# A change to a kernel

A Trainium2 kernel in raw Bass. Each change is traced through the code before it is run; then its result is given, and at the end why.

## The inputs

The reference program's inputs, by name, type and shape:

~~~text
L0_attn_a_x: float32 [4, 1024, 128]
L0_attn_a_w_in: float32 [128, 128]
L0_attn_a_w_x: float32 [128, 96]
L0_attn_a_w_dt: float32 [64, 128]
L0_attn_a_b_dt: float32 [128]
L0_attn_a_A_log: float32 [128, 16]
L0_attn_a_Dp: float32 [128]
L0_attn_b_w_in: float32 [128, 384]
L0_attn_b_b_in: float32 [384]
L0_attn_b_w_conv: float32 [384, 1, 3]
L0_attn_b_b_conv: float32 [384]
L0_attn_b_w1: float32 [3, 64]
L0_attn_b_b1: float32 [64]
L0_attn_b_w2: float32 [64, 64]
L0_attn_b_b2: float32 [64]
L0_attn_b_w3: float32 [64, 128]
L0_attn_b_filt_bias: float32 [128]
L0_attn_b_w_out: float32 [128, 128]
L0_attn_b_b_out: float32 [128]
L0_ffn_Wr: float32 [128, 8]
L0_ffn_br: float32 [8]
L0_ffn_W1: float32 [8, 128, 128]
L0_ffn_b1: float32 [8, 128]
L0_ffn_W2: float32 [8, 128, 128]
L0_ffn_b2: float32 [8, 128]
~~~

## The kernel

This version passes the check below. Parts that the changes do not touch are left out, as marked.

~~~python
from contextlib import ExitStack
import numpy as np
import concourse.bass as bass
from concourse import mybir
F32 = mybir.dt.float32
BF16 = mybir.dt.bfloat16
I32 = mybir.dt.int32
ALU = mybir.AluOpType
ACT = mybir.ActivationFunctionType
AX = mybir.AxisListType.X
P = 128
BATCH, SEQ, D = 4, 1024, 128
TOKENS = BATCH * SEQ
TILES = TOKENS // P
BT = SEQ // P
HALF = SEQ // 2
HT = HALF // P
STATES = 16
RANK = 64
GROUP = P // STATES
GROUPS = D // GROUP
PARTS = 3
QUARTER = 32
QG = QUARTER // GROUP
EXPERTS = 8
# ... lines 26 to 29 left out
EPS = 1e-5
WIDE = D + 1
ZEROED = 16 * (3 * BATCH + 1)
C_ID, C_FLIP, C_TRI = 0, P, 2 * P
C_SEL = 3 * P
C_RED = C_SEL + QG * P
C_RANK = C_RED + QG * QUARTER
# ... lines 37 to 39 left out
def constant_table():
# ... lines 41 to 45 left out
    for s in range(QG):
        for part in range(PARTS):
            for p in range(P):
                t[part * QUARTER + s * GROUP + p % GROUP, C_SEL + s * P + p] = 1.0
    for s in range(QG):
        t[r, C_RED + s * QUARTER + s * GROUP + r % GROUP] = 1.0
# ... lines 52 to 55 left out
CREDIT = 2 * GROUPS
# ... lines 57 to 85 left out
def need(eng, sem, count):
    eng.wait_ge(sem, count + CREDIT)
def alone(plan, eng, name):
    eng.sem_inc(plan.passed[name], 1)
def bank(ps, i, n=1):
    return ps[:, i * HALF:(i + n) * HALF]
def build(nc, t):
    with ExitStack() as ctx:
        ps = ctx.enter_context(nc.psum_tensor("ps", [P, 8 * HALF], F32))
        plan = Plan(nc, ctx, ctx)
        m = {"x": plan.sb("x", [P, TOKENS]),
# ... lines 97 to 99 left out
             "stats": plan.sb("stats", [P, BT, 6]), "moments": plan.sb("moments", [P, BT, 2]),
             "spread": plan.sb("spread", [P, 3, TILES]), "neg_mean": plan.sb("neg_mean", [P, 3, TILES]),
# ... lines 102 to 106 left out
        with ExitStack() as early:
            plan.memory = early
            m["zeroed"] = plan.dma_sem("zeroed")
            m["skip"], m["skip_in"] = plan.sb("skip", [P, 1]), plan.dma_sem("skip_in")
# ... lines 111 to 116 left out
def project(plan, ps, m, t):
# ... lines 118 to 120 left out
    m["states"] = states = sb("states", [P, GROUPS * SEQ])
    exp_z, sp_all = states[:, GROUPS * SEQ - 2 * TOKENS:GROUPS * SEQ - TOKENS], states[:, GROUPS * SEQ - TOKENS:]
# ... lines 123 to 129 left out
    stats, moments = sb("in_stats", [P, 2, HT, 6]), sb("in_moments", [P, 2, HT, 2])
    spread, rstd = sb("in_spread", [P, 2, HT]), sb("in_rstd", [P, 2, HT])
# ... lines 132 to 135 left out
    a_p = sb("a_p", [P, GROUPS])
    m["scale_p"], m["bias_p"] = scale_p, bias_p = sb("scale_p", [P, GROUPS]), sb("bias_p", [P, GROUPS])
    m["sel"], m["red"] = sb("sel", [P, QG * P], BF16), sb("red", [P, QG * QUARTER])
    part, rest = sb("part", [P, PARTS * SEQ], BF16), sb("rest", [P, SEQ])
    dtu = sb("dtu", [P, SEQ])
    m["stack"] = stack = sb("stack", [PARTS * QUARTER, QUARTER // GROUP, TOKENS], BF16)
# ... lines 142 to 154 left out
    def _(sp):
# ... lines 156 to 160 left out
        sp.dma_start(m["skip"][:, :], t["a_Dp"].rearrange("(d o) -> d o", o=1)).then_inc(m["skip_in"], 16)
# ... lines 162 to 167 left out
        for b in range(BATCH):
# ... lines 169 to 172 left out
            for a in range(PARTS):
                sp.dma_start(stack[a * QUARTER:(a + 1) * QUARTER, :, b * SEQ:(b + 1) * SEQ],
                             m["steps"][:, (b * PARTS + a) * SEQ:(b * PARTS + a + 1) * SEQ].rearrange(
                                 "(q r) s -> r q s", r=QUARTER)).then_inc(stacked[b], 16)
# ... lines 177 to 181 left out
    def _(pool):
# ... lines 183 to 186 left out
        def remainder(b):
# ... lines 188 to 190 left out
            pool.tensor_tensor(rest[:, :], sp_all[:, bass.ds(b * SEQ, SEQ)], part[:, 0:SEQ], ALU.subtract).then_inc(rest_done, 1)
        def deviation(b):
            for q in range(2):
                need(pool, moments_done, b * 2 + (q + 1))
                pool.tensor_tensor(rstd[:, q, :], spread[:, q, :], m["neg_half"][:, 0:HT], ALU.pow).then_inc(rstd_done, 1)
        deviation(0)
        deviation(1)
        with pool.Fori(1, BATCH - 1) as b:
            for q in range(2):
                need(pool, moments_done, b * 2 + (q + 3))
                pool.tensor_tensor(rstd[:, q, :], spread[:, q, :], m["neg_half"][:, 0:HT], ALU.pow).then_inc(rstd_done, 1)
# ... lines 202 to 206 left out
    def _(act):
# ... lines 208 to 216 left out
        act.copy(w_low[:, :], ps[0:RANK, HALF:HALF + D])
        act.copy(w_b[:, :], ps[:, 2 * HALF:2 * HALF + P])
        act.copy(w_c[:, :], ps[:, 3 * HALF:3 * HALF + P]).then_inc(fold_done, 1)
        need(act, fold_psum, 3)
        act.copy(w_z[:, :], ps[:, 4 * HALF:4 * HALF + D]).then_inc(fold_done, 1)
        def logarithm(b):
            need(act, exp_done, b * 2 + 2)
            cols = bass.ds(b * SEQ, SEQ)
            act.activation(exp_z[:, cols], exp_z[:, cols], ACT.Ln, bias=1.0).then_inc(ln_done, 1)
        def first_part(b):
            need(act, sp_done, b + 1)
            need(act, parts_free, b)
            act.copy(part[:, 0:SEQ], sp_all[:, bass.ds(b * SEQ, SEQ)]).then_inc(hi_done, 1)
# ... lines 230 to 232 left out
        def tokens(b):
            for q in range(2):
                need(act, xt_psum, b * 2 + (q + 1))
                need(act, c_psum, b * 2 + q - 1)
                act.copy(xn_t[:, q, :], bank(ps, q)).then_inc(xt_ready, 1)
        def projections(b, q):
            cols = bass.ds(b * SEQ + q * HALF, HALF)
            need(act, z_psum, b * 2 + (q + 1))
            act.activation(abs_z[:, q, :], bank(ps, 2), ACT.Abs, bias=b_dt[:, 0:1]).then_inc(abs_done, 1)
            need(act, u_psum, b * 2 + (q + 1))
            act.copy(u[:, cols], bank(ps, 3)).then_inc(u_taken, 1)
            need(act, b_psum, b * 2 + (q + 1))
            act.copy(inp[:, cols], bank(ps, 4)).then_inc(b_taken, 1)
            need(act, c_psum, b * 2 + (q + 1))
            act.copy(c_rows[:, cols], bank(ps, 5)).then_inc(c_taken, 1)
        def exponentials(b):
            for q in range(2):
                need(act, abs_done, b * 2 + (q + 1))
                act.activation(exp_z[:, bass.ds(b * SEQ + q * HALF, HALF)], abs_z[:, q, :], ACT.Exp,
# ... lines 252 to 271 left out
    def _(dve):
        def statistics_of(b, q):
            for i in range(HT):
                dve.bn_stats(stats[:, q, i, :], x[:, bass.ds(b * SEQ + (q * HT + i) * D, D)])
            dve.drain()
            for i in range(HT):
                dve.bn_aggr(moments[:, q, i, :], stats[:, q, i, :])
            dve.drain()
            dve.tensor_scalar(spread[:, q, :], moments[:, q, :, 1], EPS, None, ALU.add).then_inc(moments_done, 1)
        def normalize(b, q):
            need(dve, rstd_done, b * 2 + (q + 1))
            need(dve, xt_psum, b * 2 + q - 1)
            for i in range(HT):
                last = dve.tensor_scalar(xn[:, q, i * D:(i + 1) * D], x[:, bass.ds(b * SEQ + (q * HT + i) * D, D)],
                                         moments[:, q, i, 0:1], rstd[:, q, i:i + 1], ALU.subtract, ALU.mult)
            last.then_inc(xn_ready, 1)
        def positive(b, q):
            need(dve, abs_done, b * 2 + (q + 1))
            dve.tensor_scalar(sp_all[:, bass.ds(b * SEQ + q * HALF, HALF)], bank(ps, 2), b_dt[:, 0:1], 0.0,
                              ALU.add, ALU.max).then_inc(z_taken, 1)
        def softplus(b):
            cols = bass.ds(b * SEQ, SEQ)
            dve.drain()
            need(dve, ln_done, b + 1)
            dve.tensor_tensor(sp_all[:, cols], sp_all[:, cols], exp_z[:, cols], ALU.add).then_inc(sp_done, 1)
        def step_times_u(b):
            cols = bass.ds(b * SEQ, SEQ)
            dve.drain()
            need(dve, q_psum, b)
            need(dve, u_taken, b * 2 + 2)
            dve.scalar_tensor_tensor(out=dtu[:, :], in0=sp_all[:, cols], scalar=DT_MIN / (DT_MAX - DT_MIN), in1=u[:, cols],
                                     op0=ALU.add, op1=ALU.mult).then_inc(dtu_done, 1)
# ... lines 304 to 306 left out
        def input_rows(b):
            cols = bass.ds(b * SEQ, SEQ)
            need(dve, q_psum, b + 1)
            dve.tensor_tensor(inp[:, cols], inp[:, cols], bank(ps, 6, 2), ALU.mult).then_inc(inp_done, 1)
# ... lines 311 to 317 left out
        dve.tensor_copy(m["sel"][:, :], const[:, C_SEL:C_SEL + QG * P])
        dve.tensor_copy(m["red"][:, :], const[:, C_RED:C_RED + QG * QUARTER])
        dve.wait_ge(x_in[1], 16)
        dve.wait_ge(weights_in, 16 * 4)
        for q in range(2):
            statistics_of(1, q)
            positive(0, q)
            normalize(1, q)
        need(dve, a_exp, 1)
        dve.tensor_scalar(a_neg[:, :], a_neg[:, :], -1.0, None, ALU.mult)
        dve.tensor_scalar(scale_p[:, :], a_p[:, :], -(DT_MAX - DT_MIN), None, ALU.mult)
        dve.tensor_scalar(bias_p[:, :], a_p[:, :], -DT_MIN, None, ALU.mult)
        dve.drain()
        rep = a_neg[:, :].rearrange("p (n o) -> p n o", o=1).broadcast_to([P, STATES, GROUP])
        dve.tensor_scalar(a_range[:, :].rearrange("p (n j) -> p n j", j=GROUP), rep, DT_MAX - DT_MIN, None,
                          ALU.mult).then_inc(a_made, 1)
        dve.wait_ge(x_in[2], 16)
        dve.wait_ge(x_in[3], 16)
        with dve.Fori(1, BATCH - 1) as b:
            statistics_of(b + 1, 0)
            softplus(b - 1)
            positive(b, 0)
            step_times_u(b - 1)
            normalize(b + 1, 0)
            statistics_of(b + 1, 1)
            positive(b, 1)
            normalize(b + 1, 1)
            third_part(b - 1)
            input_rows(b - 1)
        softplus(BATCH - 2)
        step_times_u(BATCH - 2)
        positive(BATCH - 1, 0)
        positive(BATCH - 1, 1)
        third_part(BATCH - 2)
        input_rows(BATCH - 2)
        softplus(BATCH - 1)
        step_times_u(BATCH - 1)
        third_part(BATCH - 1)
        input_rows(BATCH - 1)
    @plan.on("tensor")
    def _(pe):
        pe.wait_ge(ident_in, 16)
        pe.wait_ge(weights_in, 16 * 4)
        pe.transpose(ps[:, 0:D], w_in[:, :], ident).then_inc(fold_psum, 1)
        need(pe, fold_done, 1)
        rep = lambda a: a.rearrange("p (n o) -> p n o", o=1).broadcast_to([P, STATES, GROUP])
        pe.matmul(ps[0:RANK, HALF:HALF + D], w_x[:, 0:RANK], w_in_t[:, :], start=True, stop=True)
        pe.matmul(ps[:, 2 * HALF:2 * HALF + P], w_in_t[:, :], rep(w_x[:, RANK:RANK + STATES]), start=True, stop=True)
        pe.matmul(ps[:, 3 * HALF:3 * HALF + P], w_in_t[:, :], rep(w_x[:, RANK + STATES:]), start=True,
                  stop=True).then_inc(fold_psum, 1)
        need(pe, fold_done, 2)
        pe.matmul(ps[:, 4 * HALF:4 * HALF + D], w_low[:, :], w_dt[:, :], start=True, stop=True).then_inc(fold_psum, 1)
        need(pe, fold_done, 3)
        def transpose(b, q):
            need(pe, xn_ready, b * 2 + (q + 1))
            need(pe, xt_ready, b * 2 + q - 1)
            for i in range(HT):
                last = pe.transpose(ps[:, q * HALF + i * P:q * HALF + (i + 1) * P], xn[:, q, i * D:(i + 1) * D], ident)
            last.then_inc(xt_psum, 1)
        def products(b, q):
            need(pe, xt_ready, b * 2 + (q + 1))
            for w, at, full, taken in ((w_z, 2, z_psum, z_taken), (w_in, 3, u_psum, u_taken),
                                       (w_b, 4, b_psum, b_taken), (w_c, 5, c_psum, c_taken)):
                need(pe, taken, b * 2 + q)
                pe.matmul(bank(ps, at), w[:, :], xn_t[:, q, :], start=True, stop=True).then_inc(full, 1)
        def step_products(b):
            need(pe, dtu_done, b + 1)
            need(pe, inp_done, b)
            for q in range(2):
                last = pe.matmul(bank(ps, 6 + q), a_range[:, :], dtu[:, q * HALF:(q + 1) * HALF], start=True, stop=True)
            last.then_inc(q_psum, 1)
        for q in range(2):
            transpose(0, q)
        for q in range(2):
            products(0, q)
        with pe.Fori(1, BATCH) as b:
            for q in range(2):
                transpose(b, q)
            products(b, 0)
            step_products(b - 1)
            products(b, 1)
        step_products(BATCH - 1)
ON_DVE = (2, 5, 8, 11, 14)
SLOTS = [u % 3 for u in range(GROUPS - 1)] + [1]
# ... lines 402 to 407 stand in the diff
        j -= 1
    return j
def upto(u, on_dve):
    mine = [v for v in range(GROUPS) if (v in ON_DVE) == on_dve]
    return (u // GROUPS) * len(mine) + sum(1 for v in mine if v <= u % GROUPS)
def scan(plan, ps, m, t):
    x, const, u_all = m["x"], m["const"], m["u"]
    inp, c_rows, sel, red, stack = m["inp"], m["c_rows"], m["sel"], m["red"], m["stack"]
    ident = const[:, C_ID:C_ID + P]
    h = m["states"]
    y_t = m["scratch"][:, 0:SEQ]
    skip, skip_in = m["skip"], m["skip_in"]
    warm = plan.sb("warm", [P, 1])
    dt_psum, summed, y_psum = plan.sems("tensor", "dt_psum summed y_psum")
    decay_ready = plan.sem("scalar", "decay_ready")
    scanned, prod_dve, y_taken, x_added = plan.sems("vector", "scanned prod_dve y_taken x_added")
    prod_pool = plan.sem("gpsimd", "prod_pool")
    n_dve, n_pool = len(ON_DVE), GROUPS - len(ON_DVE)
    group = lambda u: QG * (u % QUARTERS) + u // QUARTERS
    slot = lambda u: bank(ps, 2 * SLOTS[u], 2)
    def need_products(eng, b, u):
        need(eng, prod_dve, b * n_dve + upto(u, True))
        need(eng, prod_pool, b * n_pool + upto(u, False))
    @plan.on("tensor")
    def _(pe):
        def broadcast(b, u):
            need(pe, scanned, b * GROUPS + before(u, lambda v: SLOTS[v] == SLOTS[u]) + 1)
            g = group(u)
            for q in range(2):
# ... lines 437 to 466 stand in the diff
                row(0, False)
# ... lines 468 to 476 stand in the diff
        with act.Fori(0, BATCH) as b:
            for u in range(GROUPS):
                need(act, dt_psum, b * GROUPS + (u + 1))
                act.activation(slot(u), slot(u), ACT.Exp, scale=m["scale_p"][:, group(u):group(u) + 1],
                               bias=m["bias_p"][:, group(u):group(u) + 1]).then_inc(decay_ready, 1)
    def multiply(eng, done, b, u):
        need(eng, scanned, b * GROUPS + (u + 1))
        if eng is plan.nc.gpsimd:
            alone(plan, eng, "gpsimd")
        eng.tensor_tensor(h[:, u * SEQ:(u + 1) * SEQ], h[:, u * SEQ:(u + 1) * SEQ], c_rows[:, bass.ds(b * SEQ, SEQ)],
                          ALU.mult).then_inc(done, 1)
# ... lines 488 to 520 stand in the diff
            for u in range(GROUPS):
                if u not in ON_DVE:
                    multiply(pool, prod_pool, b, u)
def late_memory(plan, m, t):
    sb = plan.sb
    for name, shape, dt in (
            ("w_r", [P, EXPERTS], F32), ("b_r", [P, EXPERTS], F32), ("b1", [P, EXPERTS], F32), ("b2", [P, EXPERTS * D], F32),
            ("rx", [P, 2, SEQ], F32), ("rx_t", [P, 2, SEQ], F32), ("gated", [P, 2, BT, WIDE], F32), ("back", [P, BATCH, SEQ], F32),
            ("logit", [P, BT, EXPERTS], F32), ("top", [P, BT], F32), ("below", [P, 2, BT, EXPERTS], F32),
            ("prob", [P, 2, BT, EXPERTS], F32), ("ranked", [P, BT, EXPERTS], F32), ("first", [P, 2, BT], F32),
            ("onehot", [P, 2, BT, EXPERTS], BF16), ("own", [P, EXPERTS], F32), ("prior", [P, 2, EXPERTS], BF16),
            ("total", [P, BT], F32), ("gate", [P, 2, BT], F32), ("cum", [P, BT, EXPERTS], F32), ("pos", [P, BT], F32),
            ("kept", [P, BT], F32), ("inside", [P, BT], F32), ("row", [P, BT], F32), ("offset", [P, BT], F32),
            ("weight", [P, TILES], F32), ("put", [P, 2, BT], I32),
            ("e_w1", [P, 4, D], F32), ("e_w2", [P, 4, D], F32), ("home", [P, EXPERTS, HT], I32), ("unfilled", [P, 2, HT], F32), ("rows", [P, 4, HT, WIDE], F32), ("rows_t", [P, 2, HALF], F32),
            ("hidden", [P, 2, HALF], F32), ("reply", [P, EXPERTS, HALF], F32)):
        m[name] = sb(name, shape, dt)
    m["router_in"] = plan.dma_sem("router_in")
    @plan.on("sync")
    def _(sp):
        for dst, src in ((m["w_r"], t["f_Wr"]), (m["b_r"], t["f_br"].rearrange("(o e) -> o e", o=1).broadcast_to([P, EXPERTS])),
# ... lines 542 to 557 stand in the diff
                       ALU.pow).then_inc(chained, 1)
    need(pool, chained, count)
    return pool.tensor_tensor(m["shift"][:, use, tiles], m["neg_mean"][:, use, tiles], m["rstd"][:, use, tiles], ALU.mult)
class Router:
    TRANSPOSED, LOGITS, COUNTS = 0, 6, 7
    def __init__(self, plan, ps, m, tr):
        self.plan, self.ps, self.m, self.tr = plan, ps, m, tr
        self.moments = plan.sem("vector", "r_moments")
        self.rstd = plan.sem("gpsimd", "r_rstd")
        self.exp, self.gated = plan.sems("scalar", "r_exp r_gated")
        self.logit_psum, self.count_psum = plan.sems("tensor", "r_logit_psum r_count_psum")
        self.normal, self.logit_read, self.below, self.hot, self.gate, self.placed = plan.sems(
            "vector", "r_normal r_logit_read r_below r_hot r_gate r_placed")
        self.put_done = [plan.dma_sem(f"put{b}") for b in range(BATCH)]
    def scattered(self, n):
        return self.put_done[n % BATCH], (n // BATCH + 1) * 16 * BT
    def normalize(self, dve, n):
        m, use = self.m, 0 if n < BATCH else 2
        need(dve, self.rstd, 1 if n < BATCH else n - BATCH + 2)
        need(dve, self.tr.full, self.tr.at("r", n - 2))
        need(dve, self.gated, (n - 1) * BT)
        for i in range(BT):
            tile = n % BATCH * BT + i
            dve.tensor_scalar(m["rx"][:, n % 2, i * D:(i + 1) * D], m["x"][:, tile * D:(tile + 1) * D],
                              m["rstd"][:, use, tile:tile + 1], m["shift"][:, use, tile:tile + 1],
                              ALU.mult, ALU.add).then_inc(self.normal, 1)
    def transpose(self, pe, n):
        self.tr.transpose(pe, "r", n, self.m["rx"][:, n % 2, :], self.normal, n * BT + 1)
    def copy(self, act, n):
        need(act, self.logit_psum, n - 1)
        self.tr.copy(act, "r", n, self.m["rx_t"][:, n % 2, :])
    def logits(self, pe, n):
        self.tr.need_copy(pe, "r", n)
        need(pe, self.logit_read, n)
        for i in range(BT):
            last = pe.matmul(self.ps[:, self.LOGITS * HALF + i * EXPERTS:self.LOGITS * HALF + (i + 1) * EXPERTS],
                             self.m["rx_t"][:, n % 2, i * P:(i + 1) * P], self.m["w_r"][:, :], start=True, stop=True)
        last.then_inc(self.logit_psum, 1)
    def choose(self, dve, n):
        m, q = self.m, n % 2
        wide = lambda a: a.rearrange("p (i o) -> p i o", o=1).broadcast_to([P, BT, EXPERTS])
        same = lambda a: a.rearrange("p (o e) -> p o e", o=1).broadcast_to([P, BT, EXPERTS])
        rank = same(m["const"][:, C_RANK:C_RANK + EXPERTS])
        need(dve, self.logit_psum, n + 1)
        dve.tensor_tensor(m["logit"][:, :, :], bank(self.ps, self.LOGITS)[:, 0:BT * EXPERTS].rearrange("p (i e) -> p i e", e=EXPERTS),
                          same(m["b_r"][:, :]), ALU.add).then_inc(self.logit_read, 1)
        dve.drain()
        dve.tensor_reduce(m["top"][:, :], m["logit"][:, :, :], AX, ALU.max)
        dve.drain()
        need(dve, self.exp, n - 1)
        dve.tensor_tensor(m["below"][:, q, :, :], m["logit"][:, :, :], wide(m["top"][:, :]), ALU.subtract).then_inc(self.below, 1)
        dve.drain()
        dve.scalar_tensor_tensor(out=m["ranked"][:, :, :], in0=m["below"][:, q, :, :], scalar=0.0, in1=rank,
                                 op0=ALU.is_equal, op1=ALU.mult)
        dve.drain()
        dve.tensor_reduce(m["first"][:, q, :], m["ranked"][:, :, :], AX, ALU.max)
        dve.drain()
        need(dve, self.count_psum, n - 1)
        dve.tensor_tensor(m["onehot"][:, q, :, :], wide(m["first"][:, q, :]), rank, ALU.is_equal).then_inc(self.hot, 1)
        if n % BATCH < BATCH - 1:
            dve.drain()
            dve.tensor_reduce(m["own"][:, :], m["onehot"][:, q, :, :].rearrange("p i e -> p e i"), AX, ALU.add)
            dve.drain()
            need(dve, self.count_psum, n)
            dve.tensor_tensor(m["prior"][:, 1 - q, :], m["prior"][:, q, :], m["own"][:, :], ALU.add)
    def probabilities(self, act, n):
        need(act, self.below, n + 1)
        need(act, self.placed, n - 1)
        act.activation(self.m["prob"][:, n % 2, :, :], self.m["below"][:, n % 2, :, :], ACT.Exp).then_inc(self.exp, 1)
    def count(self, pe, n):
        m, q, at = self.m, n % 2, self.COUNTS * HALF
        need(pe, self.hot, n + 1)
        need(pe, self.placed, n)
        counts = self.ps[:, at:at + BT * EXPERTS]
        pe.matmul(counts, m["tri"][:, :], m["onehot"][:, q, :, :].rearrange("p i e -> p (i e)"), start=True, stop=False)
        for i in range(BT - 1):
            pe.matmul(self.ps[:, at + (i + 1) * EXPERTS:at + BT * EXPERTS], m["ones"][:, :],
                      m["onehot"][:, q, i:i + 1, :].broadcast_to([P, BT - 1 - i, EXPERTS]), start=False, stop=False)
        pe.matmul(counts, m["ones"][:, :], m["prior"][:, q:q + 1, :].broadcast_to([P, BT, EXPERTS]),
                  start=False, stop=True).then_inc(self.count_psum, 1)
    def place(self, dve, n):
# ... lines 639 to 641 left out
        dve.tensor_reduce(m["total"][:, :], m["prob"][:, q, :, :], AX, ALU.add)
        dve.drain()
# ... lines 644 to 646 left out
        dve.tensor_tensor(m["cum"][:, :, :], bank(self.ps, self.COUNTS)[:, 0:BT * EXPERTS].rearrange("p (i e) -> p i e", e=EXPERTS),
                          m["onehot"][:, q, :, :], ALU.mult)
        dve.drain()
        dve.tensor_reduce(m["pos"][:, :], m["cum"][:, :, :], AX, ALU.add)
        dve.drain()
        dve.tensor_scalar(m["kept"][:, :], m["pos"][:, :], float(CAP), None, ALU.is_lt)
        dve.scalar_tensor_tensor(out=m["inside"][:, :], in0=m["pos"][:, :], scalar=float(CAP), in1=m["pos"][:, :],
                                 op0=ALU.is_lt, op1=ALU.mult)
        dve.drain()
        dve.scalar_tensor_tensor(out=m["row"][:, :], in0=m["first"][:, q, :], scalar=-float(CAP), in1=m["inside"][:, :],
                                 op0=ALU.mult, op1=ALU.add)
        dve.tensor_tensor(m["weight"][:, b * BT:(b + 1) * BT], m["kept"][:, :], m["gate"][:, q, :], ALU.mult)
        dve.drain()
        dve.scalar_tensor_tensor(out=m["offset"][:, :], in0=m["row"][:, :], scalar=float(EXPERTS * CAP), in1=token,
                                 op0=ALU.add, op1=ALU.subtract)
        dve.drain()
        dve.tensor_tensor(m["offset"][:, :], m["offset"][:, :], m["kept"][:, :], ALU.mult)
        dve.drain()
# ... lines 665 to 667 left out
        dve.tensor_tensor(m["put"][:, q, :], m["offset"][:, :], token, ALU.add).then_inc(self.placed, 1)
# ... lines 669 to 676 left out
    def scatter(self, pool, n):
        m, q = self.m, n % 2
        need(pool, self.placed, n + 1)
        for i in range(BT):
            need(pool, self.gated, n * BT + i + 1)
            pool.indirect_dma_start(out=m["slots"][n // BATCH], out_offset=bass.IndirectOffsetOnAxis(m["put"][:, q, i:i + 1], 0),
                                    in_=m["gated"][:, q, i, :], in_offset=None).then_inc(self.put_done[n % BATCH], 16)
class Transposer:
    def __init__(self, plan, ps, m, order):
        self.ps, self.m, self.order = ps, m, order
# ... lines 687 to 689 left out
    def transpose(self, pe, who, n, src, ready, first):
        at = self.at(who, n)
        for i in range(BT):
            if i % HT == 0:
                need(pe, self.left, at - 3 + i // HT)
            need(pe, ready, first + (i if who != "v" else 0))
            last = pe.transpose(self.ps[:, i * P:(i + 1) * P], src[:, i * D:(i + 1) * D], self.m["const"][:, C_ID:C_ID + P])
            if i % HT == HT - 1:
                last.then_inc(self.full, 1)
    def copy(self, act, who, n, dst):
        at = self.at(who, n)
        for h in range(2):
            need(act, self.full, at - 1 + h)
            act.copy(dst[:, h * HALF:(h + 1) * HALF], bank(self.ps, h)).then_inc(self.left, 1)
    def need_copy(self, pe, who, n, h=1):
        need(pe, self.left, self.at(who, n) - 1 + h)
class Experts:
    ROWS, HIDDEN, REPLY = 0, 2, 4
    PAIRS = EXPERTS // 2
    def __init__(self, plan, ps, m, t, router):
        self.plan, self.ps, self.m, self.t, self.router = plan, ps, m, t, router
# ... lines 711 to 716 left out
        self.all_sent = 16 * EXPERTS * HT
# ... lines 718 to 738 left out
    def tensor(self, pe, layer):
        m, ps, ident = self.m, self.ps, self.m["const"][:, C_ID:C_ID + P]
        with pe.Fori(0, self.PAIRS // 2) as c:
            for k in range(2):
                e = c * 4 + (layer * EXPERTS + 2 * k)
                pe.wait_ge(self.rows_in[k], c * 16 + (layer * (self.PAIRS // 2) + 1) * 16)
                for q in range(2):
                    need(pe, self.rows_t, e + (q - 1))
                    for j in range(HT):
                        last = pe.transpose(ps[:, (self.ROWS + q) * HALF + j * P:(self.ROWS + q) * HALF + (j + 1) * P],
                                            m["rows"][:, 2 * k + q, j, 0:D], ident)
                    last.then_inc(self.rows_psum, 1)
                pe.wait_ge(self.w_in[k], c * 32 + (layer * (self.PAIRS // 2) + 1) * 32)
                for q in range(2):
                    need(pe, self.rows_t, e + (q + 1))
                    need(pe, self.hidden, e + (q - 1))
                    pe.matmul(bank(ps, self.HIDDEN + q), m["e_w1"][:, 2 * k + q, :], m["rows_t"][:, q, :], start=True,
                              stop=True).then_inc(self.hidden_psum, 1)
                for q in range(2):
                    need(pe, self.hidden, e + (q + 1))
                    need(pe, self.reply, e + (q - 1))
                    for j in range(HT):
                        last = pe.matmul(ps[:, (self.REPLY + q) * HALF + j * D:(self.REPLY + q) * HALF + (j + 1) * D],
                                         m["hidden"][:, q, j * P:(j + 1) * P], m["e_w2"][:, 2 * k + q, :], start=True, stop=True)
                    last.then_inc(self.reply_psum, 1)
    def scalar(self, act, layer):
        m, ps = self.m, self.ps
        with act.Fori(0, self.PAIRS) as c:
            e = c * 2 + layer * EXPERTS
            for q in range(2):
                need(act, self.rows_psum, e + (q + 1))
                need(act, self.hidden_psum, e + (q - 1))
                act.copy(m["rows_t"][:, q, :], bank(ps, self.ROWS + q)).then_inc(self.rows_t, 1)
            for q in range(2):
                need(act, self.hidden_psum, e + (q + 1))
                need(act, self.reply_psum, e + (q - 1))
                act.activation(m["hidden"][:, q, :], bank(ps, self.HIDDEN + q), ACT.Relu,
                               bias=m["b1"][:, bass.ds(c * 2 + q, 1)]).then_inc(self.hidden, 1)
    def vector(self, dve, layer):
        m, ps = self.m, self.ps
        if layer:
            dve.wait_ge(self.sent, self.all_sent)
        with dve.Fori(0, self.PAIRS // 2) as c:
            for k in range(2):
                dve.drain()
                dve.wait_ge(self.rows_in[k], c * 16 + (layer * (self.PAIRS // 2) + 1) * 16)
                carried = m["rows"][:, 2 * k:2 * k + 2, :, D]
                own = m["const"][:, bass.ds(c * (4 * HT) + (C_SLOT + 2 * k * HT), 2 * HT)].rearrange("p (e j) -> p e j", j=HT)
                dve.scalar_tensor_tensor(out=m["unfilled"][:, :, :], in0=carried, scalar=0.0, in1=own, op0=ALU.is_equal, op1=ALU.mult)
                dve.drain()
                dve.tensor_tensor(m["home"][:, bass.ds(c * 4 + 2 * k, 2), :], carried, m["unfilled"][:, :, :], ALU.add).then_inc(self.home, 1)
                for q in range(2):
                    e = c * 4 + (2 * k + q)
                    need(dve, self.reply_psum, c * 4 + (layer * EXPERTS + 2 * k + q + 1))
                    dve.tensor_tensor(m["reply"][:, bass.ds(e, 1), :].rearrange("p o (j d) -> p (o j) d", d=D),
                                      bank(ps, self.REPLY + q).rearrange("p (j d) -> p j d", d=D),
                                      m["b2"][:, bass.ds(e * D, D)].rearrange("p (o d) -> p o d", o=1).broadcast_to([P, HT, D]),
                                      ALU.add).then_inc(self.reply, 1)
    def gpsimd(self, pool, layer):
        m = self.m
        for e in range(EXPERTS):
            need(pool, self.reply, layer * EXPERTS + e + 1)
            for j in range(HT):
                pool.indirect_dma_start(out=m["answers"], out_offset=bass.IndirectOffsetOnAxis(m["home"][:, e, j:j + 1], 0),
                                        in_=m["reply"][:, e, j * D:(j + 1) * D], in_offset=None).then_inc(self.sent, 16)
class Answers:
# ... lines 805 to 814 left out
    def add(self, dve, layer, b):
        m = self.m
        dve.wait_ge(self.got[b], (layer + 1) * 16)
        for i in range(BT):
            tile = b * BT + i
            last = dve.scalar_tensor_tensor(out=m["x"][:, tile * D:(tile + 1) * D], in0=m["back"][:, b, i * D:(i + 1) * D],
                                            scalar=m["weight"][:, tile:tile + 1], in1=m["x"][:, tile * D:(tile + 1) * D],
                                            op0=ALU.mult, op1=ALU.add)
        last.then_inc(self.added, 1)
class Conv:
    U0, Y, U2, OUT = 2, 2, 4, 4
    PAD = TAPS - 1
    def __init__(self, plan, ps, m, t, tr):
        self.plan, self.ps, self.m, self.t, self.tr = plan, ps, m, t, tr
# ... lines 829 to 841 left out
        self.mlp_psum, self.flip_psum, self.u_psum, self.y_psum, self.o_psum = plan.sems(
# ... lines 843 to 845 left out
        self.mlp, self.moments, self.s_done, self.y_read, self.z_done, self.x_done = plan.sems(
# ... lines 847 to 859 left out
    def filter_sync(self, sp):
# ... lines 861 to 864 left out
        shifted = bass.AP(tensor=taps.tensor, offset=taps.offset, ap=[[1, P], [1, 2 * P]])
# ... lines 866 to 869 left out
    def filter_tensor(self, pe):
        at = lambda i: slice((2 + i) * HALF, (2 + i) * HALF + 1)
# ... lines 872 to 877 left out
        pe.matmul(self.ps[0:1, 4 * HALF:4 * HALF + D], self.col[:, 1, 3:4], self.w3[:, :], start=True, stop=True).then_inc(self.mlp_psum, 1)
    def toeplitz_tensor(self, pe):
        pe.wait_ge(self.taps_in, 16)
        pe.matmul(self.ps[:, 5 * HALF:5 * HALF + 2 * P], self.m["const"][:, C_FLIP:C_FLIP + P], self.flipped[:, :], start=True,
# ... lines 882 to 890 left out
    def toeplitz_scalar(self, act):
        need(act, self.flip_psum, 1)
        act.copy(self.toep[:, :], self.ps[:, 5 * HALF:5 * HALF + 2 * P]).then_inc(self.toep_done, 1)
    def filter_vector(self, dve):
        dve.wait_ge(self.weights_in, self.n_weights)
        for layer, bias in ((0, self.b1), (1, self.b2)):
            c = lambda i: self.col[:, layer, i:i + 1]
            need(dve, self.mlp_psum, layer + 1)
            dve.tensor_tensor(c(0), self.ps[0:FW, (2 + layer) * HALF:(2 + layer) * HALF + 1], bias[:, :], ALU.add).then_inc(self.mlp, 1)
            need(dve, self.mlp_exp, layer + 1)
            dve.tensor_scalar(c(1), c(1), 1.0, None, ALU.add)
            dve.drain()
            dve.reciprocal(c(2), c(1))
            dve.drain()
            dve.tensor_tensor(c(3), c(0), c(2), ALU.mult).then_inc(self.mlp, 1)
        need(dve, self.mlp_exp, 3)
        need(dve, self.mlp_psum, 3)
        dve.tensor_tensor(self.row[:, 2, :], self.ps[0:1, 4 * HALF:4 * HALF + D], self.row[:, 1, :], ALU.mult).then_inc(self.mlp, 1)
# ... lines 909 to 920 left out
    def streams(self, pe, b):
        for s, at in enumerate((self.U0, self.U2)):
# ... lines 923 to 926 left out
            for q in range(2):
                self.tr.need_copy(pe, "c", b, q)
                last = pe.matmul(bank(self.ps, at + q), self.w_in[:, s, :], self.xt[:, b % 2, q * HALF:(q + 1) * HALF],
                                 start=True, stop=True)
            last.then_inc(self.u_psum, 1)
    def take_streams(self, act, b):
        q = b % 2
        for s, at in enumerate((self.U0, self.U2)):
            need(act, self.u_psum, 2 * b + s + 1)
            need(act, self.s_done, 2 * b - 2 + s)
            act.activation(self.u[:, q, s, self.PAD:], bank(self.ps, at, 2), ACT.Identity,
# ... lines 938 to 945 left out
    def taps(self, dve, b):
        q = b % 2
        for j in range(1, TAPS):
            for s in range(2):
                if j == 1:
                    need(dve, self.s_first, 2 * b + s + 1)
                last = dve.scalar_tensor_tensor(out=self.s[:, q, s, :], in0=self.u[:, q, s, j:j + SEQ],
                                                scalar=self.w_tap[:, s, j:j + 1], in1=self.s[:, q, s, :],
                                                op0=ALU.mult, op1=ALU.add)
                if j == TAPS - 1:
                    last.then_inc(self.s_done, 1)
            if j < TAPS - 1:
                dve.drain()
    def product(self, pool, b):
# ... lines 960 to 962 left out
        pool.tensor_tensor(self.v[:, q, :], self.s[:, q, 1, :], self.s[:, q, 0, :], ALU.mult).then_inc(self.v_done, 1)
    def bias(self, pool, b):
# ... lines 965 to 968 left out
        pool.tensor_tensor(x, x, self.b_out[:, :].rearrange("p (o d) -> p o d", o=1).broadcast_to([P, BT, D]),
                           ALU.add).then_inc(self.biased, 1)
    def v_transpose(self, pe, b):
        self.tr.transpose(pe, "v", b, self.v[:, b % 2, :], self.v_done, b + 1)
    def v_copy(self, act, b):
        need(act, self.y_psum, b - 1)
        self.tr.copy(act, "v", b, self.vt[:, b % 2, :])
    def long_conv(self, pe, b):
# ... lines 977 to 979 left out
        for h in range(2):
            self.tr.need_copy(pe, "v", b, h)
            first = h * HT
            steps = [(first, 2), (first + 2, 2), (first + 1, 2), (first + HT - 1, 1)] + ([(first - 1, 0)] if h else [])
            for j, tiles in steps:
                y0, t0, n = (j, 0, tiles) if tiles else (j + 1, 1, 1)
                last = pe.matmul(self.ps[:, self.Y * HALF + y0 * P:self.Y * HALF + (y0 + n) * P],
                                 self.vt[:, b % 2, j * D:(j + 1) * D], self.toep[:, t0 * P:(t0 + n) * P],
                                 start=j == first, stop=(j, tiles) == steps[-1])
        last.then_inc(self.y_psum, 1)
    def gate_y(self, dve, b):
        q = b % 2
        need(dve, self.y_psum, b + 1)
        need(dve, self.o_psum, b - 1)
        need(dve, self.v_done, b + 1)
        dve.scalar_tensor_tensor(out=self.z[:, q, :], in0=self.v[:, q, :], scalar=self.filt_bias[:, 0:1],
                                 in1=bank(self.ps, self.Y, 2), op0=ALU.mult, op1=ALU.add).then_inc(self.y_read, 1)
        dve.drain()
        dve.tensor_tensor(self.z[:, q, :], self.z[:, q, :], self.s[:, q, 0, :], ALU.mult).then_inc(self.z_done, 1)
    def output(self, pe, b):
# ... lines 1000 to 1002 left out
        for i in range(BT):
            last = pe.matmul(self.ps[:, self.OUT * HALF + i * D:self.OUT * HALF + (i + 1) * D], self.z[:, b % 2, i * P:(i + 1) * P],
                             self.w_out[:, :], start=True, stop=True)
        last.then_inc(self.o_psum, 1)
    def add(self, dve, b):
# ... lines 1008 to 1010 left out
        dve.tensor_tensor(x, x, bank(self.ps, self.OUT, 2), ALU.add).then_inc(self.x_done, 1)
        dve.drain()
# ... lines 1013 to 1017 left out
def mixtures_and_conv(plan, ps, m, t):
# ... lines 1019 to 1068 left out
    def _(dve):
# ... lines 1070 to 1076 left out
        def fetched(b):
            answers.add(dve, 0, b)
            dve.drain()
            statistics(dve, m, 1, b).then_inc(conv.moments, 1)
        def convolved(b):
            conv.add(dve, b)
            statistics(dve, m, 2, b).then_inc(router.moments, 1)
# ... lines 1084 to 1089 left out
        for b in range(BATCH):
            answers.add(dve, 1, b)
    @plan.on("gpsimd")
    def _(pool):
# ... lines 1094 to 1097 left out
        def conv_rstd(b):
            need(pool, conv.moments, b + 1)
            deviations(pool, m, 1, b, 1, c_pow, b + 1).then_inc(conv.rstd, 1)
        def router_rstd(b):
            need(pool, router.moments, b + 1)
# ... lines 1103 to 1109 left out
def kernel(**inputs):
# ... lines 1111 to 1116 left out
    a["a_A_log_p"] = a["a_A_log"].reshape(GROUPS, GROUP, STATES).transpose(2, 1, 0).reshape(P, GROUPS)
# ... lines 1118 to 1129 left out
~~~

## The check

Each version is built for the chip and then run in the instruction-level simulator with its race detector on. The run must end, and the outputs must be finite and agree with the reference within bounds. A version can fail by a data race, a semaphore race, a deadlock, NaN or inf, wrong values, a read of memory that it has not written, or a refusal by the build. The simulator fills memory that was never written with NaN and refuses most reads of bytes that still belong to an earlier tile.

## Change 1, to the kernel above

~~~diff
--- before.py
+++ after.py
@@ -402,6 +402,7 @@
 QUARTERS = D // QUARTER
 LAG = 7
 LAST_SUM = (GROUPS - 1 + LAG) % GROUPS
+AHEAD = 2
 def before(u, same):
     j = u - 1
     while not same(j % GROUPS):
@@ -437,30 +438,29 @@
                 last = pe.matmul(bank(ps, 2 * SLOTS[u] + q), sel[0:PARTS * QUARTER, (g % QG) * P:(g % QG + 1) * P],
                                  stack[:, g // QG, bass.ds(b * SEQ + q * HALF, HALF)], start=True, stop=True)
             last.then_inc(dt_psum, 1)
-        def state_sum(b, r):
+        def state_sum(b, r, q):
             need_products(pe, b, QUARTERS * r + QUARTERS - 1)
             if r == 0:
-                need(pe, x_added, b)
-            for q in range(2):
-                for c in range(QUARTERS):
-                    last = pe.matmul(ps[c * QUARTER:(c + 1) * QUARTER, (6 + q) * HALF:(7 + q) * HALF],
-                                     red[:, r * QUARTER:(r + 1) * QUARTER],
-                                     h[:, (QUARTERS * r + c) * SEQ + q * HALF:(QUARTERS * r + c) * SEQ + (q + 1) * HALF],
-                                     start=r == 0, stop=r == QG - 1)
+                need(pe, x_added, 2 * b + (q - 1))
+            for c in range(QUARTERS):
+                last = pe.matmul(ps[c * QUARTER:(c + 1) * QUARTER, (6 + q) * HALF:(7 + q) * HALF],
+                                 red[:, r * QUARTER:(r + 1) * QUARTER],
+                                 h[:, (QUARTERS * r + c) * SEQ + q * HALF:(QUARTERS * r + c) * SEQ + (q + 1) * HALF],
+                                 start=r == 0, stop=r == QG - 1)
             last.then_inc(summed, 1)
-        def back_to_tokens(b):
-            need(pe, y_taken, b + 1)
-            for i in range(BT):
+        def back_to_tokens(b, q):
+            need(pe, y_taken, 2 * b + (q + 1))
+            for i in range(q * HT, (q + 1) * HT):
                 last = pe.transpose(ps[:, 6 * HALF + i * P:6 * HALF + (i + 1) * P], y_t[:, i * P:(i + 1) * P], ident)
             last.then_inc(y_psum, 1)
         def row(b, behind):
             for u in range(GROUPS):
                 broadcast(b, u)
                 r, late = divmod(u - LAG - QUARTERS + 1, QUARTERS)
-                if u == LAST_SUM + 3 and behind:
-                    back_to_tokens(b - 1)
-                if late == 0 and (r >= 0 or behind):
-                    state_sum(b if r >= 0 else b - 1, r % QG)
+                if u - LAST_SUM - 2 in (0, 1) and behind:
+                    back_to_tokens(b - 1, u - LAST_SUM - 2)
+                if late in (0, 1) and (r >= 0 or behind):
+                    state_sum(b if r >= 0 else b - 1, r % QG, late)
         for b in range(BATCH):
             pe.wait_ge(m["stacked"][b], 16 * PARTS)
             if b == 0:
@@ -468,9 +468,11 @@
         with pe.Fori(1, BATCH) as b:
             row(b, True)
         for r in range(QG):
-            if QUARTERS * r + QUARTERS - 1 + LAG >= GROUPS:
-                state_sum(BATCH - 1, r)
-        back_to_tokens(BATCH - 1)
+            for q in range(2):
+                if QUARTERS * r + QUARTERS - 1 + LAG + q >= GROUPS:
+                    state_sum(BATCH - 1, r, q)
+        for q in range(2):
+            back_to_tokens(BATCH - 1, q)
     @plan.on("scalar")
     def _(act):
         act.activation(warm[:, :], m["bias_p"][:, 0:1], ACT.Exp)
@@ -488,33 +490,38 @@
     @plan.on("vector")
     def _(dve):
         dve.wait_ge(skip_in, 16)
-        def take_sums(b):
-            need(dve, summed, b * QG + QG)
-            dve.scalar_tensor_tensor(out=y_t[:, :], in0=u_all[:, bass.ds(b * SEQ, SEQ)], scalar=skip[:, 0:1],
-                                     in1=bank(ps, 6, 2), op0=ALU.mult, op1=ALU.add).then_inc(y_taken, 1)
-        def add_to_x(b):
-            need(dve, y_psum, b + 1)
-            cols = bass.ds(b * SEQ, SEQ)
-            dve.tensor_tensor(x[:, cols], x[:, cols], bank(ps, 6, 2), ALU.add).then_inc(x_added, 1)
-            dve.drain()
-            statistics(dve, m, 0, b)
+        def take_sums(b, q):
+            need(dve, summed, 2 * QG * b + (2 * QG - 1 + q))
+            dve.scalar_tensor_tensor(out=y_t[:, q * HALF:(q + 1) * HALF], in0=u_all[:, bass.ds(b * SEQ + q * HALF, HALF)],
+                                     scalar=skip[:, 0:1], in1=bank(ps, 6 + q), op0=ALU.mult, op1=ALU.add).then_inc(y_taken, 1)
+        def add_to_x(b, q):
+            need(dve, y_psum, 2 * b + (q + 1))
+            cols = bass.ds(b * SEQ + q * HALF, HALF)
+            dve.tensor_tensor(x[:, cols], x[:, cols], bank(ps, 6 + q), ALU.add).then_inc(x_added, 1)
         def row(b, behind):
             for u in range(GROUPS):
                 need(dve, decay_ready, b * GROUPS + (u + 1))
-                need(dve, summed, b * QG + (u - GROUPS) // QUARTERS + 1)
+                need(dve, summed, 2 * (b * QG + ((u - GROUPS) // QUARTERS + 1)))
                 dve.tensor_tensor_scan(h[:, u * SEQ:(u + 1) * SEQ], slot(u), inp[:, bass.ds(b * SEQ, SEQ)], 0.0,
                                        ALU.mult, ALU.add).then_inc(scanned, 1)
                 if u - 1 in ON_DVE:
                     multiply(dve, prod_dve, b, u - 1)
-                if behind and u == LAST_SUM - 1:
-                    take_sums(b - 1)
-                if behind and u == LAST_SUM + 2:
-                    add_to_x(b - 1)
+                step = u + AHEAD - LAST_SUM
+                if behind and step in (0, 1):
+                    take_sums(b - 1, step)
+                if behind and step in (2, 3):
+                    add_to_x(b - 1, step - 2)
+                if behind and step in (4, 5):
+                    statistics(dve, m, 0, b - 1, (step - 4) * HT, HT)
         row(0, False)
         with dve.Fori(1, BATCH) as b:
             row(b, True)
-        take_sums(BATCH - 1)
-        add_to_x(BATCH - 1)
+        for q in range(2):
+            take_sums(BATCH - 1, q)
+        for q in range(2):
+            add_to_x(BATCH - 1, q)
+            dve.drain()
+            statistics(dve, m, 0, BATCH - 1, q * HT, HT)
     @plan.on("gpsimd")
     def _(pool):
         with pool.Fori(0, BATCH) as b:
@@ -542,16 +549,16 @@
                          (m["b1"], t["f_b1_t"]),
                          (m["b2"], t["f_b2"].rearrange("(o e) d -> o (e d)", o=1).broadcast_to([P, EXPERTS * D]))):
             sp.dma_start(dst[:, :], src).then_inc(m["router_in"], 16)
-def statistics(dve, m, use, b):
-    tiles = bass.ds(b * BT, BT) if not isinstance(b, int) else slice(b * BT, (b + 1) * BT)
-    for i in range(BT):
-        dve.bn_stats(m["stats"][:, i, :], m["x"][:, bass.ds(b * SEQ + i * D, D)])
+def statistics(dve, m, use, b, first=0, tiles=BT):
+    to = bass.ds(b * BT + first, tiles)
+    for i in range(tiles):
+        dve.bn_stats(m["stats"][:, first + i, :], m["x"][:, bass.ds(b * SEQ + (first + i) * D, D)])
     dve.drain()
-    for i in range(BT):
-        dve.bn_aggr(m["moments"][:, i, :], m["stats"][:, i, :])
+    for i in range(tiles):
+        dve.bn_aggr(m["moments"][:, first + i, :], m["stats"][:, first + i, :])
     dve.drain()
-    dve.tensor_scalar(m["spread"][:, use, tiles], m["moments"][:, :, 1], EPS, None, ALU.add)
-    return dve.tensor_scalar(m["neg_mean"][:, use, tiles], m["moments"][:, :, 0], -1.0, None, ALU.mult)
+    dve.tensor_scalar(m["spread"][:, use, to], m["moments"][:, first:first + tiles, 1], EPS, None, ALU.add)
+    return dve.tensor_scalar(m["neg_mean"][:, use, to], m["moments"][:, first:first + tiles, 0], -1.0, None, ALU.mult)
 def deviations(pool, m, use, first, rows, chained, count):
     tiles = slice(first * BT, (first + rows) * BT)
     pool.tensor_tensor(m["rstd"][:, use, tiles], m["spread"][:, use, tiles], m["neg_half"][:, 0:rows * BT],
~~~

### Trace

1. Hunks in order.
 - `AHEAD = 2` is a new constant.
 - PE `state_sum(b, r, q)` handles one half: bank 6 or 7, one `summed` increment per half, wait on `x_added`.
 - PE `back_to_tokens(b, q)` handles four transposes, with `y_taken` and `y_psum` counted per half.
 - PE `row` and the PE tail have new step tests.
 - DVE `take_sums` and `add_to_x` are split by half. The `dve.drain()` and the statistics call leave `add_to_x`.
 - DVE `row` has new steps for sums, adds and statistics, and the tail is rewritten.
 - `statistics` gains `first` and `tiles`, touching `stats`, `moments`, `spread` and `neg_mean`.

2. Constants: QG = 4, QUARTERS = 4, GROUPS = 16, HT = 4, LAG = 7, LAST_SUM = 22 % 16 = 6. SLOTS repeats 0,1,2, with slot 1 for u = 15. Slots use banks 0 to 5, and the sums use banks 6 and 7.

3. PE schedule. `divmod(u - 10, 4)` gives:
 - u=2,3: (r=2, q=0,1) of b-1
 - u=6,7: r=3 of b-1
 - u=10,11: r=0 of b
 - u=14,15: r=1 of b
 `back_to_tokens(b-1, q)` falls at u=8,9. In the tail, `4r+3+7+q >= 16` gives 10,11,14,15 for r=0,1 (skipped) and 18 or more for r=2,3 (run). Each half sum is issued exactly once, eight per batch.

4. Does `take_sums` wait for enough? It waits for `8b+7+q`. The seventh increment is (3,0) and the eighth is (3,1). Bank 6 is complete at the first and bank 7 at the second. This closes.

5. Can a scan overwrite `h` before its sum has read it? The wait is `2*(4b + (u-16)//4 + 1)`:
 - u=0..3: 8b-6, both halves of r=0 of b-1
 - u=4..7: 8b-4
 - u=8..11: 8b-2
 - u=12..15: 8b
 Each covers the matching quarter. For b=0 the least is -6, and CREDIT = 32 makes it 26. This closes.

6. Banks 6 and 7 reused. `state_sum(b,0,q)` waits `x_added >= 2b+q-1`. After batch b-1's first half the count is 2(b-1)+1 = 2b-1, after the second 2b. Transposes i=0..3 write bank 6 after `y_taken >= 2b+1`; i=4..7 write bank 7 after 2b+2. When PE writes one bank, DVE may be reading the other, and the Trainium skill's PSUM page counts a collision only within one bank and quadrant. The `start` at r=0 clears one bank's quadrant, and each quadrant has its own matmul. This closes.

7. `y_t`. `take_sums(b,q)` rewrites a half whose transposes were seen finished by `add_to_x(b-1,q)` through `y_psum`. The transposes read only their own half, after `y_taken`. This closes.

8. Deadlock? DVE calls `take_sums(b-1,0)` after scan 4. PE supplies it at u=6, where broadcast 6 (slot 0) needs scan 3. `take_sums(b-1,1)` comes after scan 5; PE u=7 needs scan 4. `add_to_x(b-1,0)` comes after scan 6; PE u=8 needs scan 5. `add_to_x(b-1,1)` comes after scan 7; PE u=9 needs scan 6. PE u=10 then needs `x_added` 2b-1, given at DVE u=6. The products of b-1 are complete after its scan 15 and the multiplies. No cycle.

9. The removed drain. The old `add_to_x` wrote `x`, ran `dve.drain()`, then called `statistics`. Now step = u-4: the add of half 0 is at u=6, half 1 at u=7, statistics of half 0 at u=8, half 1 at u=9. DVE order:
 - u=6: scan 6, multiply 5, add half 0
 - u=7: scan 7, add half 1
 - u=8: scan 8, `dve.bn_stats(m["stats"][:, first + i, :], m["x"][...])` on half 0
 No drain stands between the write and the read of the same columns.

10. Does some semaphore imply that add half 0 finished? The candidates:
 - Scan 7 waits `decay_ready` 16b+8, and broadcast 7 waited only for scan 4.
 - Add half 1 waits `y_psum` 2b; PE u=9 waited for `scanned` 16b+7, which is scan 6, issued before add half 0.
 - Scan 8 waits `decay_ready` 16b+9; broadcast 8 waited for scan 5. Its `summed` wait, 8b-2, is older.
 - The only consumer of `x_added` is PE u=10, and nothing from there reaches DVE by u=8.
 - Self-waits come only in `multiply`: v=5 at u=6 precedes the add, and v=8 comes at u=9.
 So no wait orders this read after write.

11. Does queue order suffice? The Vector page of the Trainium skill says that the pipeline flush does not make a same-engine read-after-write safe. It also reports that a semaphore or one intervening DVE op removed the stale read on the chip. Here scan 7, add half 1 and scan 8 intervene, so stale values are unlikely. A detector built on ordering edges, however, gets none. The kernel itself waits on `scanned` before `multiply(u-1)` although scan u lies between, and `softplus` drains although other instructions follow `positive`.

12. Is half 1 exposed likewise? The add at u=7 is followed by the drains inside `statistics` at u=8, before the reads at u=9. Half 1 closes. In the tail `dve.drain()` stands between each add and its statistics, and that closes too.

13. `statistics` itself. `bass.ds(b * BT + first, tiles)` gives 4 or 8 columns, matching `moments[:, first:first + tiles, ...]`. Default callers keep 8 tiles. `stats` and `moments` are separated by drains, and old readers have drained before rewriting. Shapes agree. `2 * b` on a loop value has the factor on the left; nothing printed decides against it.

14. Weighing. Counts, banks and progress all hold. The one fault is at u=8 for every b from 1: `add_to_x(b-1,0)` writes `x` and `bn_stats` reads it on the same engine with neither drain nor semaphore. Values would probably be right, so the forecast is a reported data race. What leaves room for a pass is a detector that accepts in-order engine distance.

Verdict before the run: it fails with a data race (chance of passing: 36 in 100).

### Result

The version failed with a data race.

~~~text
RaceCondition: Single-core race (core 0)
READ(x) without proper synchronization with prior op WRITE(x) which is DVE instruction #168, but this READ is only synchronized with DVE instructions through #166.
Prior Instruction I-1010 : DVE TensorTensor out=[dt.float32@x_set:R[DVE_tmp_1011][[4096, 128], [1, 512]]] in=[dt.float32@x_set:R[DVE_tmp_1011][[4096, 128], [1, 512]], dt.float32@ps_set+3072:[[4096, 128], [1, 512]]] op=AluOpType.add  update:S[x_added]++1
Current Instruction I-1035 : DVE BNStats out=[dt.float32@stats_set:[[48, 128], [1, 6]]] in=[dt.float32@x_set:R[DVE_tmp_1011][[4096, 128], [1, 128]]] 
~~~

## Trying a fix

Steps 9 and 10 found this fault. WRITE #168 is `add_to_x(b - 1, 0)`, since `ps_set+3072` is bank 6; the `BNStats` READ of `x` is ordered only through #166. A `dve.drain()` before the in-row `statistics` call supplies the order, as in the tail.

~~~diff
--- before.py
+++ after.py
@@ -513,4 +513,5 @@
                     add_to_x(b - 1, step - 2)
                 if behind and step in (4, 5):
+                    dve.drain()
                     statistics(dve, m, 0, b - 1, (step - 4) * HT, HT)
         row(0, False)
~~~

The drain at u=8 comes after both adds and before the first `bn_stats`, so the reads of `x` follow the completed writes. The drain at u=9 is harmless. A drain waits only for DVE work already issued, so it adds no count, no memory and no cycle with PE. The remaining risk is a second fault hidden by the first, likely in the last batch or in left-out consumers of `spread` and `neg_mean`. Chance of passing: 90 in 100.

The patched version passed the check.

The run confirms that draining ahead of the in-row `statistics` call removes the report; the patched version was not run on a chip. The patch cures the fault. Its drain at u=9 orders more than needed, since the drains inside `statistics` at u=8 already cover the add of half 1. The patch keeps the split by halves.

## Why change 1 failed

The check wants a drain or a semaphore between a write and a later read of the same bytes, even on one engine: the message shows the demand, and the passing run shows that a drain meets it. Before the change, `add_to_x` held the add, `dve.drain()` and `statistics(dve, m, 0, b)` together.

On a chip, the Trainium skill's Vector page says the pipeline flush does not make this safe, but that one intervening DVE op removed the stale read in its measurements. Scan 7, the add of half 1 and scan 8 intervene, so harm is unlikely; not run.

The trace in hindsight. The forecast was right. Steps 9 and 10 decided it: the drain that left `add_to_x`, and the finding that no wait covers the add. Step 10 has one false phrase: "The only consumer of `x_added` is PE u=10". `state_sum(b, 0, 1)` also waits on it at u=11; the conclusion stands. The result settles the doubt left in step 14: the detector does not accept distance in the engine's order. The patched version, with its counts unchanged, bears out steps 4 to 8 for the simulator, and its pass agrees with step 12 on the tail.

To carry over. When a change moves a Vector write and its later read apart, check that some drain still stands between them; it need not be the old one, as half 1 shows. If none does, follow each wait back to the last Vector instruction it covers and compare that with the write.
